# A change to a kernel

A Trainium2 kernel in raw Bass. Each change is traced through the code before it is run; then its result is given, and at the end why.

## The inputs

From the reference program:

~~~python
kernel_name = 'mk_flamingo_gated_d1_seqx_r8_9b2ece'
~~~

The reference program's inputs, by name, type and shape:

~~~text
x: float32 [2, 512, 128]
ctx_1024: float32 [2, 77, 128]
g_xattn: float32 [1]
g_ffn: float32 [1]
L0_xattn_Wq: float32 [128, 128]
L0_xattn_bq: float32 [128]
L0_xattn_Wk: float32 [128, 128]
L0_xattn_bk: float32 [128]
L0_xattn_Wv: float32 [128, 128]
L0_xattn_bv: float32 [128]
L0_ffn_w12: float32 [8, 512, 128]
L0_ffn_w3: float32 [8, 128, 256]
L0_ffn_gate_w: float32 [8, 128]
~~~

## The kernel

This version passes the check below.

~~~python
import concourse.bass as bass
from concourse import mybir
from contextlib import ExitStack
F32 = mybir.dt.float32
F32R = mybir.dt.float32r
U32 = mybir.dt.uint32
ALU = mybir.AluOpType
ACT = mybir.ActivationFunctionType
AX = mybir.AxisListType
P = 128
B = 2
T = 4
TOK = P * T
D = 128
J = 77
E = 8
HALVES = 2 * E
WCOL = 3 * P
EPS = 1e-5
SCALE = float(D) ** -0.5
C_WK, C_CTX, C_BK, C_BQ = 0, D, D + B * J, D + B * J + 1
COLS_A = C_BQ + 1
C_WV, C_GATE, C_GX, C_GF, C_BV = 0, D, D + E, D + E + 1, D + E + 2
COLS_B = C_BV + 1
DX = D + E
C_SUM, C_VAL, C_VG, DS = 0, 1, 1 + D, DX + 1
PIECES = (2, 2, 4, 4, 4)
PIECE_OF = [q for q, n in enumerate(PIECES) for _ in range(n)]
STEPS = B * HALVES
RING = 8
SHORT = 4
SPLIT = 4
PARTS_0 = (1, 1, 2, 4)
PART_OF = [q for q, n in enumerate(PARTS_0) for _ in range(n)]
LOW_BY_VECTOR = STEPS - 1
HIGH_BY_POOL = (0, 1)
HALF_COLS = [slice(0, TOK // 2), slice(TOK // 2, TOK)]
HALF_TILES = [slice(0, T // 2), slice(T // 2, T)]
def hid_done(s):
    if s < 7:
        return 0
    if s <= 11:
        return {7: 1, 8: 3, 9: 5, 10: 6, 11: 8}[s]
    if s <= 16:
        return s - 3
    late = {17: 14, 18: 14, 19: 16, 20: 17, 21: 18, 22: 20, 23: 21, 24: 22, 25: 24, 26: 25, 27: 27}
    return late.get(s, s)
def high_done(s):
    return hid_done(s - 1) if s < 29 else s
def down_done(s):
    if s < 11:
        return 0
    return {11: 1, 12: 2, 13: 4, 14: 5, 15: 7}.get(s, s - 7)
def high_weights_done(s):
    if s < 3:
        return 8
    return min(2 * s + 4, HALVES)
def bring_step(g):
    late = {0: 7, 1: 8, 2: 9, 3: 10, 4: 11, 8: 20, 9: 22, 10: 23, 11: 24, 12: 25, 13: 26, 14: 28, 15: 30}
    return late.get(g, 2 * g + 2)
def bank_of(s):
    return s if s < 3 else (s - 3) % 2
def build(nc, x, params_a, params_q, params_b, weights, out, scratch_0, scratch):
    x_rows = x.rearrange("b (p i) d -> b p i d", i=T)
    out_rows = out.rearrange("b (p i) d -> b p i d", i=T)
    with ExitStack() as ctx:
        def sb(name, shape, dt=F32):
            return ctx.enter_context(nc.sbuf_tensor(name, shape, dt))
        def bank(name):
            return ctx.enter_context(nc.psum_tensor(name, [P, 512], F32))
        def sem(name):
            return ctx.enter_context(nc.semaphore(name))
        par_a = sb("par_a", [P, COLS_A])
        par_q = sb("par_q", [P, D])
        par_b = sb("par_b", [P, COLS_B])
        w_raw = sb("w_raw", [P, HALVES, WCOL])
        w_hi = sb("w_hi", [P, HALVES, WCOL], F32R)
        w_lo = sb("w_lo", [P, HALVES, WCOL], F32R)
        x_in = sb("x_in", [P, B, T, D])
        id_gate = sb("id_gate", [P, DX])
        ident = id_gate[:, 0:D]
        gate_c = id_gate[:, D:DX]
        centre = sb("centre", [P, P])
        zeros_r = sb("zeros_r", [P, P], F32R)
        minus_half = sb("minus_half", [P, T])
        table_load = sb("table_load", [P, T])
        number = sb("number", [P, T, 2, E])
        gates = sb("gates", [P, 2])
        half_gate = sb("half_gate", [P, 2])
        wq_sum = sb("wq_sum", [P, 1])
        wq_centred = sb("wq_centred", [P, D])
        gate_pair = sb("gate_pair", [P, 2, E], F32R)
        k_col = sb("k_col", [P, B * J])
        a_col = sb("a_col", [P, B * J])
        c_all = sb("c_all", [P, B, J])
        v_col = sb("v_col", [P, B * J])
        v_row = sb("v_row", [J, B, DS])
        sc_part = sb("sc_part", [P, T, E])
        stats = sb("stats", [P, 2 * B, T, 6])
        moments = sb("moments", [P, 2 * B, T, 2])
        var_eps = sb("var_eps", [P, 2 * B, T])
        rstd = sb("rstd", [P, 2 * B, T])
        part_sum = sb("part_sum", [P, T])
        part_gap = sb("part_gap", [P, T])
        x_col = sb("x_col", [P, B, TOK])
        sim = sb("sim", [P, B, T, J])
        top = sb("top", [P, B, T])
        e_row = sb("e_row", [P, B, T, J])
        shift_n = sb("shift_n", [P, T])
        e_sum = sb("e_sum", [P, T])
        e_inv = sb("e_inv", [P, B, T])
        e_col = sb("e_col", [J, B, TOK])
        x2 = sb("x2", [P, B, T, D])
        x2_n = sb("x2_n", [P, B, T, D])
        x2_hi = sb("x2_hi", [P, B, TOK], F32R)
        x2_lo = sb("x2_lo", [P, B, TOK], F32R)
        sc = sb("sc", [P, B, T, E])
        diff = sb("diff", [P, B, T])
        half_tanh = sb("half_tanh", [P, B, T])
        p12 = sb("p12", [P, B, T, 2])
        prob = sb("prob", [P, B, E, T])
        prob_t = sb("prob_t", [P, B, P // 4])
        spread_b = sb("spread_b", [P, E, TOK])
        silu = sb("silu", [P, SHORT, TOK])
        glu = sb("glu", [P, RING, TOK])
        hid = sb("hid", [P, SHORT, TOK])
        hid_hi = sb("hid_hi", [P, RING, TOK], F32R)
        hid_lo = sb("hid_lo", [P, RING, TOK], F32R)
        y_col = x_col
        y_rest = x_col[:, 0]
        y_out = x2_n
        H1 = [bank("H1a"), bank("H1b")]
        H2 = [bank("H2a"), bank("H2b")]
        PB = [bank("PBa"), bank("PBb")]
        Y = [bank("Ya"), bank("Yb")]
        H1.append(PB[0])
        H2.append(PB[1])
        def tiles(b_, n=D):
            return b_[:, 0:T * n].rearrange("p (i n) -> p i n", n=n)
        ps_k, ps_a, ps_c, ps_v = H1[0], H1[1], H2[0], H2[1]
        ps_vc, ps_g = H2[1], H2[0][:, 0:E]
        ps_x = [[PB[0], PB[0], Y[1], Y[1]], [Y[1]] * T]
        ps_sim = [[PB[1], Y[0], H1[0], H1[1]], [Y[1]] * T]
        ps_e = [[PB[0], H2[0], PB[0], PB[0]], [Y[1]] * T]
        ps_o = [[PB[1], H2[1], H1[0], H1[1]], [Y[1]] * T]
        ps_og, ps_xg = (Y[0][:, k * T * E:(k + 1) * T * E].rearrange("p (i n) -> p i n", n=E) for k in range(2))
        ps_x2 = [[PB[1], PB[1], PB[0], PB[0]], [Y[1]] * T]
        ps_gate = Y[1]
        room = [Y[b][:, 160:] for b in range(B)]
        best = [r[:, 0:32].rearrange("p (i e) -> p i e", e=E) for r in room]
        which = [r[:, 32:64].bitcast(U32).rearrange("p (i e) -> p i e", e=E) for r in room]
        hot = [r[:, 64:128].rearrange("p (i r e) -> p i r e", r=2, e=E) for r in room]
        pr = [r[:, 128:192].rearrange("p (i r e) -> p i r e", r=2, e=E) for r in room]
        gap_0 = room[0][:, 224:228]
        ps_rest = H1[bank_of(STEPS - 2)]
        ps_fin = [Y[0], H2[bank_of(STEPS - 2)], H1[bank_of(STEPS - 1)]]
        def tile_of(banks, b, i, n=D):
            return tiles(banks[b][i], n)[:, i]
        s_x = [sem("x_landed0"), sem("x_landed1")]
        s_par_a, s_par_q, s_par_b = sem("params_a_landed"), sem("params_q_landed"), sem("params_b_landed")
        s_w = [sem(f"weights_landed{q}") for q in range(len(PIECES))]
        s_out = sem("out_written")
        s_scratch_0, s_spread_0 = sem("probs0_in_scratch"), [sem(f"probs0_spread{q}") for q in range(len(PARTS_0))]
        s_scratch, s_spread = sem("probs_in_scratch"), [sem(f"probs_spread{q}") for q in range(E // 2)]
        s_const, s_zeros, s_gates, s_gp = sem("pool_consts"), sem("zeros_ready"), sem("gates_ready"), sem("gate_weights_ready")
        s_kps, s_k, s_wqs, s_wq = sem("k_psum"), sem("k_ready"), sem("wq_mean_ready"), sem("wq_centred_ready")
        s_aps, s_a, s_cps, s_c = sem("a_psum"), sem("a_ready"), sem("c_psum"), sem("c_ready")
        s_vcps, s_vc, s_vps, s_v = sem("v_columns_psum"), sem("v_columns_ready"), sem("v_psum"), sem("v_ready")
        s_centre, s_gps, s_g = sem("centre_ready"), sem("gate_psum"), sem("gate_ready")
        s_xgps, s_ec1 = sem("x_gate_psum"), sem("exp_columns_ready1")
        s_stats1, s_var1 = sem("x_stats_ready1"), sem("x_variance_steps1")
        s_og, s_inv, s_sc0 = sem("gate_attended_psum"), sem("inverse_sums_ready"), sem("scores_ready0")
        s_chain = sem("vector_chain")
        s_var, s_rstd = sem("variance_ready"), sem("rstd_ready")
        s_xt, s_xc = sem("x_transposed_psum"), sem("x_columns_ready")
        s_sim, s_top, s_exp = sem("sim_psum"), sem("top_ready"), sem("exp_ready")
        s_et, s_ec, s_o = sem("exp_transposed_psum"), sem("exp_columns_ready"), sem("attended_psum")
        s_xn, s_nmr, s_gsc = sem("x2_normed_ready"), sem("minus_mean_rstd_ready"), sem("gate_scores_psum")
        s_x2t, s_xhi, s_xlo = sem("x2_transposed_psum"), sem("x2_hi_ready"), sem("x2_lo_ready")
        s_diff, s_gap = sem("score_gap_ready"), sem("gap_tanh_ready")
        s_p12 = sem("two_probs_ready")
        s_pp = sem("probs_transposed")
        s_h1, s_h2 = sem("h1_psum"), sem("h2_psum")
        s_pb1 = sem("probs_brought_psum")
        s_silu, s_glu, s_hid = sem("silu_ready"), sem("glu_ready"), sem("hidden_ready")
        s_hhi, s_hlo, s_hlo_v = sem("hidden_hi_ready"), sem("hidden_lo_ready"), sem("hidden_lo_ready_vector")
        s_y = sem("y_added")
        s_whi, s_whi_p, s_wlo = sem("w_hi_ready"), sem("w_hi_ready_pool"), sem("w_lo_ready")
        s_yc, s_yt, s_fin = sem("y_columns_ready"), sem("y_transposed_psum"), sem("result_ready")
        block = ctx.enter_context(nc.Block())
        @block.sync
        def _(sp):
            sp.dma_start(x_in[:, 0], x_rows[0]).then_inc(s_x[0], 16)
            sp.dma_start(par_q[:], params_q).then_inc(s_par_q, 16)
            sp.dma_start(x_in[:, 1], x_rows[1]).then_inc(s_x[1], 16)
            for q, n in enumerate(PIECES):
                if q == 1:
                    sp.wait_ge(s_x[1], 16)
                h = sum(PIECES[:q])
                sp.dma_start(w_raw[:, h:h + n], weights[:, h:h + n]).then_inc(s_w[q], 16)
            def store_probs(b, place, landed):
                sp.wait_ge(s_pp, b + 1)
                for q in range(4):
                    sp.dma_start(place.rearrange("e (i q t) -> q (e i) t", i=T, q=4)[q],
                                 prob_t[q * P // 4:(q + 1) * P // 4, b]).then_inc(landed, 16)
                sp.wait_ge(landed, 16 * 4)
            store_probs(0, scratch_0, s_scratch_0)
            for q, n in enumerate(PARTS_0):
                e = sum(PARTS_0[:q])
                sp.dma_start(spread_b[:, e:e + n],
                             scratch_0[e:e + n].unsqueeze(0).broadcast_to([P, n, TOK])).then_inc(s_spread_0[q], 16)
            store_probs(1, scratch, s_scratch)
            for q in range(E // 2):
                sp.wait_ge(s_pb1, 2 * q + 2)
                sp.dma_start(spread_b[:, 2 * q:2 * q + 2],
                             scratch[2 * q:2 * q + 2].unsqueeze(0).broadcast_to([P, 2, TOK])).then_inc(s_spread[q], 16)
            sp.wait_ge(s_fin, 1)
            sp.dma_start(out_rows[0], y_out[:, 0]).then_inc(s_out, 16)
            for half, rows in enumerate(HALF_TILES):
                sp.wait_ge(s_fin, 2 + 2 * half)
                sp.dma_start(out_rows[1][:, rows], y_out[:, 1, rows]).then_inc(s_out, 16)
            sp.wait_ge(s_out, 16 * 3)
        @block.gpsimd
        def _(pool):
            pool.memset(ident, 0.0).then_inc(s_const, 1)
            pool.memset(minus_half[:], -0.5).then_inc(s_const, 1)
            pool.wait_ge(s_const, 2)
            pool.affine_select(out=ident, in_=ident, compare_op=ALU.not_equal, fill=1.0, base=0,
                               pattern=[[-1, P]], channel_multiplier=1).then_inc(s_const, 1)
            pool.iota(number[:], pattern=[[0, T], [0, 2], [1, E]], base=0, channel_multiplier=0,
                      allow_small_or_imprecise_dtypes=True).then_inc(s_const, 1)
            pool.wait_ge(s_const, 3)
            pool.tensor_scalar(centre[:], ident, -1.0 / D, None, ALU.add).then_inc(s_centre, 1)
            def power(k, batch, which_tiles):
                pool.wait_ge(s_var, k + 1)
                pool.tensor_tensor(out=rstd[:, batch, which_tiles], in0=var_eps[:, batch, which_tiles],
                                   in1=minus_half[:, which_tiles], op=ALU.pow).then_inc(s_rstd, 1)
            def w_high(h):
                pool.wait_ge(s_w[PIECE_OF[h]], 16)
                pool.tensor_copy(w_hi[:, h], w_raw[:, h]).then_inc(s_whi_p, 1)
            def w_low(h):
                if h in HIGH_BY_POOL:
                    pool.wait_ge(s_whi_p, HIGH_BY_POOL.index(h) + 1)
                else:
                    pool.wait_ge(s_whi, h + 1 - sum(k < h for k in HIGH_BY_POOL))
                pool.tensor_tensor(out=w_lo[:, h], in0=w_raw[:, h], in1=w_hi[:, h], op=ALU.subtract).then_inc(s_wlo, 1)
            def low_part(s):
                pool.wait_ge(s_hhi, s + 1)
                if s >= RING:
                    pool.wait_ge(s_y, s - RING + 1)
                pool.tensor_tensor(out=hid_lo[:, s % RING], in0=hid[:, s % SHORT], in1=hid_hi[:, s % RING],
                                   op=ALU.subtract).then_inc(s_hlo, 1)
            power(0, 0, slice(0, T))
            for h in range(2):
                w_high(h)
                w_low(h)
            pool.wait_ge(s_stats1, T)
            pool.tensor_tensor(out=part_gap[:], in0=stats[:, 1, :, 1], in1=stats[:, 1, :, 4], op=ALU.subtract).then_inc(s_var1, 1)
            pool.tensor_tensor(out=part_sum[:], in0=stats[:, 1, :, 2], in1=stats[:, 1, :, 5], op=ALU.add).then_inc(s_var1, 1)
            pool.wait_ge(s_var1, 1)
            pool.tensor_tensor(out=part_gap[:], in0=part_gap[:], in1=part_gap[:], op=ALU.mult).then_inc(s_var1, 1)
            pool.wait_ge(s_var1, 2)
            pool.tensor_scalar(part_sum[:], part_sum[:], 1.0 / D, EPS, ALU.mult, ALU.add).then_inc(s_var1, 1)
            pool.wait_ge(s_var1, 3)
            pool.tensor_scalar(part_gap[:], part_gap[:], 0.25, None, ALU.mult).then_inc(s_var1, 1)
            power(1, 2, HALF_TILES[0])
            pool.wait_ge(s_var1, 5)
            pool.tensor_tensor(out=var_eps[:, 1], in0=part_sum[:], in1=part_gap[:], op=ALU.add).then_inc(s_var1, 1)
            pool.wait_ge(s_var1, 6)
            pool.tensor_tensor(out=rstd[:, 1], in0=var_eps[:, 1], in1=minus_half[:], op=ALU.pow).then_inc(s_rstd, 1)
            power(2, 2, HALF_TILES[1])
            pool.wait_ge(s_xn, T)
            w_low(2)
            pool.wait_ge(s_gates, 1)
            pool.tensor_scalar(half_gate[:, 0:1], gates[:, 1:2], 0.5, None, ALU.mult).then_inc(s_gp, 1)
            pool.tensor_scalar(half_gate[:, 1:2], gates[:, 1:2], -0.5, None, ALU.mult).then_inc(s_gp, 1)
            gate_w = par_b[:, C_GATE:C_GATE + E]
            pool.wait_ge(s_par_b, 16)
            pool.tensor_copy(gate_pair[:, 0], gate_w).then_inc(s_gp, 1)
            pool.wait_ge(s_gp, 3)
            pool.tensor_tensor(out=gate_pair[:, 1], in0=gate_w, in1=gate_pair[:, 0], op=ALU.subtract).then_inc(s_gp, 1)
            for h in range(3, 14):
                if h == 12:
                    power(3, 3, slice(0, T))
                w_low(h)
            for h in range(14, HALVES):
                low_part(h - 14)
                w_low(h)
            for s in range(2, 6):
                low_part(s)
            for s in range(6, STEPS):
                if s != LOW_BY_VECTOR:
                    low_part(s)
        @block.scalar
        def _(act):
            act.dma_start(par_a[:], params_a).then_inc(s_par_a, 16)
            act.dma_start(par_b[:], params_b).then_inc(s_par_b, 16)
            act.wait_ge(s_const, 2)
            act.activation(table_load[:], minus_half[:], ACT.Exp)
            def w_high(h):
                act.wait_ge(s_w[PIECE_OF[h]], 16)
                act.activation(w_hi[:, h], w_raw[:, h], ACT.Copy).then_inc(s_whi, 1)
            def x_columns(b, k, cols):
                act.wait_ge(s_xt, k + 1)
                act.activation(x_col[:, b, cols], ps_x[b][2 * k % T][:, cols], ACT.Copy).then_inc(s_xc, 1)
            def exps(b, i, tops):
                act.wait_ge(s_top, tops)
                act.activation(e_row[:, b, i], sim[:, b, i], ACT.Exp, bias=top[:, b, i:i + 1]).then_inc(s_exp, 1)
            def exp_columns(b, k, first, n):
                cols = slice(first * P, (first + n) * P)
                act.wait_ge(s_et, k + 1)
                act.activation(e_col[:, b, cols], ps_e[b][first][0:J, cols], ACT.Copy).then_inc(s_ec, 1)
            def x2_high(b, k, cols):
                act.wait_ge(s_x2t, k + 1)
                act.activation(x2_hi[:, b, cols], ps_x2[b][2 * k % T][:, cols], ACT.Copy).then_inc(s_xhi, 1)
            def gap(b):
                act.wait_ge(s_diff, b + 1)
                act.activation(half_tanh[:, b], diff[:, b], ACT.Tanh, scale=-0.5).then_inc(s_gap, 1)
                act.wait_ge(s_gp, 2)
                act.wait_ge(s_gap, b + 1)
                for r in range(2):
                    act.activation(p12[:, b, :, r], half_tanh[:, b], ACT.Identity, bias=half_gate[:, 0:1],
                                   scale=half_gate[:, 1 - r:2 - r]).then_inc(s_p12, 1)
            def bring(g):
                e = g % E
                act.wait_ge(s_spread[e // 2] if g >= E else s_spread_0[PART_OF[e]], 16)
                if g < 2:
                    act.wait_ge(s_glu, 3)
                else:
                    act.wait_ge(s_hid, 2 * g - 2)
                act.activation(PB[g % 2][:], spread_b[:, e], ACT.Copy).then_inc(s_pb1, 1)
            act.wait_ge(s_par_q, 16)
            act.activation(wq_centred[:], par_q[:], ACT.Copy, scale=-1.0 / D, accum_out=wq_sum[:]).then_inc(s_wqs, 1)
            act.wait_ge(s_kps, 1)
            act.activation(k_col[:], ps_k[:, 0:B * J], ACT.Identity, bias=par_a[:, C_BK:C_BK + 1]).then_inc(s_k, 1)
            x_columns(0, 0, HALF_COLS[0])
            act.wait_ge(s_par_b, 16)
            act.activation(gates[:], par_b[:, C_GX:C_GX + 2], ACT.Tanh).then_inc(s_gates, 1)
            act.wait_ge(s_aps, 1)
            act.activation(a_col[:], ps_a[:, 0:B * J], ACT.Copy, scale=SCALE).then_inc(s_a, 1)
            act.wait_ge(s_cps, 1)
            act.activation(c_all[:].rearrange("p b j -> p (b j)"), ps_c[:, 0:B * J], ACT.Copy, scale=SCALE).then_inc(s_c, 1)
            x_columns(0, 1, HALF_COLS[1])
            act.wait_ge(s_vcps, 1)
            act.activation(v_col[:], ps_vc[:, 0:B * J], ACT.Identity, bias=par_b[:, C_BV:C_BV + 1]).then_inc(s_vc, 1)
            act.wait_ge(s_gps, 1)
            act.activation(gate_c, ps_g, ACT.Copy).then_inc(s_g, 1)
            exps(0, 0, 1)
            exps(0, 1, 2)
            exp_columns(0, 0, 0, 1)
            exp_columns(0, 1, 1, 1)
            exps(0, 2, 3)
            exps(0, 3, 4)
            exp_columns(0, 2, 2, 2)
            x_columns(1, 2, slice(0, TOK))
            w_high(2)
            w_high(3)
            x2_high(0, 0, HALF_COLS[0])
            for h in range(4, 8):
                w_high(h)
            x2_high(0, 1, HALF_COLS[1])
            exps(1, 0, T + 1)
            exps(1, 1, T + 1)
            exps(1, 2, T + 2)
            exps(1, 3, T + 2)
            act.activation(table_load[:], minus_half[:], ACT.Silu)
            def silu_step(s):
                act.wait_ge(s_h1, s + 1)
                if s >= SHORT:
                    act.wait_ge(s_glu, s - SHORT + 1)
                act.activation(silu[:, s % SHORT], H1[bank_of(s)][:], ACT.Silu).then_inc(s_silu, 1)
            def hidden_high(s):
                act.wait_ge(s_hid, s + 1)
                if s >= RING:
                    act.wait_ge(s_y, s - RING + 1)
                act.activation(hid_hi[:, s % RING], hid[:, s % SHORT], ACT.Copy).then_inc(s_hhi, 1)
            for s in range(STEPS):
                silu_step(s)
                for g in range(HALVES):
                    if bring_step(g) == s:
                        bring(g)
                if s == 1:
                    gap(0)
                if s < 9:
                    for j in range(high_done(s - 1) if s else 0, high_done(s) if s else 0):
                        hidden_high(j)
                for h in range(high_weights_done(s - 1), high_weights_done(s)):
                    w_high(h)
                if s >= 9:
                    for j in range(high_done(s - 1), high_done(s)):
                        hidden_high(j)
                if s in (9, 10):
                    act.wait_ge(s_nmr, 1)
                    for i in range(2 * (s - 9), 2 * (s - 9) + 2):
                        act.activation(x2_n[:, 1, i], x2[:, 1, i], ACT.Identity, bias=shift_n[:, i:i + 1],
                                       scale=rstd[:, 3, i:i + 1]).then_inc(s_xn, 1)
                if s == 13:
                    x2_high(1, 2, slice(0, TOK))
                if s == 15:
                    gap(1)
                if s == 24:
                    act.wait_ge(s_y, HALVES)
                    act.activation(y_col[:, 0], Y[0][:], ACT.Copy).then_inc(s_yc, 1)
            for j in range(high_done(STEPS - 1), STEPS):
                hidden_high(j)
            act.wait_ge(s_y, STEPS - SPLIT + 1)
            act.activation(y_col[:, 1], Y[1][:], ACT.Copy).then_inc(s_yc, 1)
            act.wait_ge(s_yt, 1)
            act.wait_ge(s_y, STEPS - SPLIT + 2)
            act.activation(y_rest[:, HALF_COLS[1]], ps_rest[:, HALF_COLS[1]], ACT.Copy).then_inc(s_yc, 1)
        @block.vector
        def _(dve):
            links = [0]
            def note(instruction):
                links[0] += 1
                instruction.then_inc(s_chain, 1)
            def all_noted():
                dve.wait_ge(s_chain, links[0])
            def chain(instruction):
                note(instruction)
                all_noted()
            dve.memset(zeros_r[:].bitcast(F32), 0.0).then_inc(s_zeros, 1)
            dve.memset(v_row[:, :, C_SUM:C_SUM + 1], 1.0).then_inc(s_zeros, 1)
            def part_stats(k, i, rows):
                note(dve.bn_stats(stats[:, k, i], rows))
            def variances(k, which_tiles):
                all_noted()
                for i in range(which_tiles.start, which_tiles.stop):
                    note(dve.bn_aggr(moments[:, k, i], stats[:, k, i]))
                all_noted()
                dve.tensor_scalar(var_eps[:, k, which_tiles], moments[:, k, which_tiles, 1], EPS, None, ALU.add).then_inc(s_var, 1)
            def sim_tile(b, i):
                note(dve.scalar_tensor_tensor(out=sim[:, b, i], in0=tile_of(ps_sim, b, i, J),
                                              scalar=rstd[:, b, i:i + 1], in1=c_all[:, b], op0=ALU.mult, op1=ALU.add))
            def top_tiles(b, which_tiles, link):
                dve.wait_ge(s_chain, link)
                dve.tensor_reduce(top[:, b, which_tiles], sim[:, b, which_tiles], AX.X, ALU.max,
                                  negate=True).then_inc(s_top, 1)
            def inverse_tile(i):
                dve.wait_ge(s_o, i + 1)
                dve.reciprocal(e_inv[:, 0, i:i + 1], ps_o[0][i][:, C_SUM:C_SUM + 1]).then_inc(s_inv, 1)
            def inverses_1():
                dve.wait_ge(s_exp, 2 * T)
                chain(dve.reduce_sum(e_sum[:], e_row[:, 1], AX.X))
                dve.reciprocal(e_inv[:, 1], e_sum[:]).then_inc(s_inv, 1)
                dve.wait_ge(s_inv, T + 1)
            def residual_tile(b, i):
                if b == 0:
                    dve.wait_ge(s_inv, i + 1)
                rows = ps_o[0][i][:, C_VAL:C_VG] if b == 0 else tile_of(ps_o, b, i)
                note(dve.scalar_tensor_tensor(out=x2[:, b, i], in0=rows, scalar=e_inv[:, b, i:i + 1], in1=x_in[:, b, i],
                                              op0=ALU.mult, op1=ALU.add))
            def exp_columns_1():
                dve.wait_ge(s_et, 4)
                dve.tensor_copy(e_col[:, 1], ps_e[1][0][0:J]).then_inc(s_ec1, 1)
            def scores_0():
                dve.wait_ge(s_og, 1)
                dve.wait_ge(s_xgps, 1)
                chain(dve.tensor_tensor(sc_part[:], ps_og, e_inv[:, 0].unsqueeze(2).broadcast_to([P, T, E]), ALU.mult))
                dve.tensor_tensor(sc[:, 0], sc_part[:], ps_xg, ALU.add).then_inc(s_sc0, 1)
            def normalise_half(half):
                dve.wait_ge(s_rstd, 2 + 2 * half)
                for i in range(2 * half, 2 * half + 2):
                    dve.tensor_scalar(x2_n[:, 0, i], x2[:, 0, i], moments[:, B, i, 0:1], rstd[:, B, i:i + 1],
                                      ALU.subtract, ALU.mult).then_inc(s_xn, 1)
            def x2_low(b, k, cols):
                dve.wait_ge(s_xhi, k + 1)
                dve.tensor_tensor(x2_lo[:, b, cols], ps_x2[b][2 * k % T][:, cols], x2_hi[:, b, cols].bitcast(F32),
                                  ALU.subtract).then_inc(s_xlo, 1)
            def best_two(b):
                if b == 1:
                    dve.wait_ge(s_gsc, 1)
                    pair = tiles(ps_gate, 2 * E).rearrange("p i (r e) -> p i e r", e=E)
                    note(dve.tensor_reduce(sc[:, 1], pair, AX.X, ALU.add))
                    all_noted()
                else:
                    dve.wait_ge(s_sc0, 1)
                for i in range(T):
                    note(dve.max(best[b][:, i], sc[:, b, i]))
                all_noted()
                if b == 0:
                    chain(dve.tensor_reduce(gap_0, best[0][:, :, 0:2], AX.X, ALU.subtract))
                    dve.tensor_tensor(diff[:, 0], gap_0, rstd[:, B], ALU.mult).then_inc(s_diff, 1)
                else:
                    dve.tensor_reduce(diff[:, 1], best[1][:, :, 0:2], AX.X, ALU.subtract).then_inc(s_diff, 1)
            def places(b):
                for i in range(T):
                    note(dve.max_index(which[b][:, i], best[b][:, i], sc[:, b, i]))
            def places_as_ones(b):
                all_noted()
                note(dve.tensor_tensor(hot[b], number[:], which[b][:, :, 0:2].unsqueeze(3).broadcast_to([P, T, 2, E]),
                                       ALU.is_equal))
            def probabilities(b):
                dve.wait_ge(s_p12, 2 * b + 2)
                all_noted()
                chain(dve.tensor_tensor(pr[b], hot[b], p12[:, b].unsqueeze(3).broadcast_to([P, T, 2, E]), ALU.mult))
                both = pr[b].rearrange("p i r e -> p i e r")
                chain(dve.tensor_reduce(prob[:, b].rearrange("p e i -> p i e"), both, AX.X, ALU.add))
                dve.transpose(prob_t[:, b], prob[:, b].rearrange("p e i -> p (e i)")).then_inc(s_pp, 1)
            def glu_step(s):
                dve.wait_ge(s_silu, s + 1)
                dve.wait_ge(s_h2, s + 1)
                if s >= RING:
                    dve.wait_ge(s_hid, s - RING + 1)
                dve.tensor_tensor(glu[:, s % RING], silu[:, s % SHORT], H2[bank_of(s)][:], ALU.mult).then_inc(s_glu, 1)
            def hidden_step(s):
                dve.wait_ge(s_glu, s + 1)
                dve.wait_ge(s_pb1, s // 2 + 1)
                if s >= SHORT:
                    dve.wait_ge(s_hlo, s - SHORT + 1)
                dve.tensor_tensor(hid[:, s % SHORT], glu[:, s % RING], PB[s // 2 % 2][:], ALU.mult).then_inc(s_hid, 1)
            all_tiles = slice(0, T)
            dve.wait_ge(s_x[0], 16)
            for i in range(T):
                part_stats(0, i, x_in[:, 0, i])
            dve.wait_ge(s_par_q, 16)
            dve.wait_ge(s_wqs, 1)
            dve.tensor_scalar(wq_centred[:], par_q[:], wq_sum[:], None, ALU.add).then_inc(s_wq, 1)
            variances(0, all_tiles)
            dve.wait_ge(s_x[1], 16)
            for i in range(T):
                dve.bn_stats(stats[:, 1, i], x_in[:, 1, i]).then_inc(s_stats1, 1)
            dve.wait_ge(s_c, 1)
            dve.wait_ge(s_rstd, 1)
            dve.wait_ge(s_sim, 1)
            sim_tile(0, 0)
            dve.wait_ge(s_sim, 2)
            sim_tile(0, 1)
            top_tiles(0, slice(0, 1), links[0] - 1)
            top_tiles(0, slice(1, 2), links[0])
            dve.wait_ge(s_sim, 3)
            sim_tile(0, 2)
            dve.wait_ge(s_sim, 4)
            sim_tile(0, 3)
            dve.wait_ge(s_gates, 1)
            dve.wait_ge(s_vps, 1)
            dve.tensor_scalar(v_row[:, :, C_VAL:C_VAL + DX], ps_v[0:J, 0:B * DX].rearrange("p (b n) -> p b n", n=DX), gates[0:J, 0:1],
                              None, ALU.mult).then_inc(s_v, 1)
            top_tiles(0, slice(2, 3), links[0] - 1)
            top_tiles(0, slice(3, 4), links[0])
            for i in range(2):
                inverse_tile(i)
                residual_tile(0, i)
            dve.wait_ge(s_chain, links[0] - 1)
            part_stats(B, 0, x2[:, 0, 0])
            dve.wait_ge(s_chain, links[0] - 1)
            part_stats(B, 1, x2[:, 0, 1])
            variances(B, HALF_TILES[0])
            inverse_tile(2)
            inverse_tile(3)
            residual_tile(0, 2)
            residual_tile(0, 3)
            all_noted()
            normalise_half(0)
            part_stats(B, 2, x2[:, 0, 2])
            part_stats(B, 3, x2[:, 0, 3])
            variances(B, HALF_TILES[1])
            x2_low(0, 0, HALF_COLS[0])
            dve.wait_ge(s_rstd, 3)
            dve.wait_ge(s_sim, 5)
            sim_tile(1, 0)
            sim_tile(1, 1)
            first_sims = links[0]
            normalise_half(1)
            top_tiles(1, HALF_TILES[0], first_sims)
            sim_tile(1, 2)
            sim_tile(1, 3)
            top_tiles(1, HALF_TILES[1], links[0])
            x2_low(0, 1, HALF_COLS[1])
            scores_0()
            dve.wait_ge(s_const, 4)
            best_two(0)
            exp_columns_1()
            places(0)
            for s in range(STEPS):
                if s >= 28:
                    hidden_step(s - 1)
                glu_step(s)
                if s == 0:
                    places_as_ones(0)
                if s == 1:
                    probabilities(0)
                if s == 2:
                    inverses_1()
                if s == 3:
                    dve.wait_ge(s_o, 5)
                    for i in range(T):
                        residual_tile(1, i)
                if s == 4:
                    all_noted()
                    for i in range(T):
                        part_stats(B + 1, i, x2[:, 1, i])
                if s == 5:
                    variances(B + 1, all_tiles)
                if s == 13:
                    x2_low(1, 2, slice(0, TOK))
                for j in range(hid_done(s - 1) if s else 0, hid_done(s) if s < 28 else 0):
                    hidden_step(j)
                if s == 8:
                    dve.wait_ge(s_rstd, 5)
                    dve.scalar_tensor_tensor(out=shift_n[:], in0=moments[:, B + 1, :, 0], scalar=-1.0, in1=rstd[:, B + 1],
                                             op0=ALU.mult, op1=ALU.mult).then_inc(s_nmr, 1)
                if s == 15:
                    best_two(1)
                    places(1)
                    places_as_ones(1)
                if s == 16:
                    probabilities(1)
                if s == 26:
                    dve.wait_ge(s_yt, 1)
                    dve.tensor_tensor(y_out[:, 0], x2[:, 0], tiles(ps_fin[0]), ALU.add).then_inc(s_fin, 1)
            hidden_step(STEPS - 1)
            s = LOW_BY_VECTOR
            dve.wait_ge(s_hhi, s + 1)
            dve.wait_ge(s_y, s - RING + 1)
            dve.tensor_tensor(hid_lo[:, s % RING], hid[:, s % SHORT], hid_hi[:, s % RING].bitcast(F32),
                              ALU.subtract).then_inc(s_hlo_v, 1)
            dve.wait_ge(s_yt, 2)
            for rows in HALF_TILES:
                dve.tensor_tensor(y_out[:, 1, rows], x2[:, 1, rows], tiles(ps_fin[1])[:, rows], ALU.add).then_inc(s_fin, 1)
            dve.wait_ge(s_yt, 3)
            dve.wait_ge(s_fin, 3)
            dve.tensor_tensor(y_out[:, 1, rows], y_out[:, 1, rows], tiles(ps_fin[2])[:, rows], ALU.add).then_inc(s_fin, 1)
        @block.tensor
        def _(pe):
            def keep_warm(passes, bank_):
                zeros = zeros_r[:].unsqueeze(1).broadcast_to([P, TOK // P, P])
                for _ in range(passes):
                    pe.matmul(tiles(bank_), zeros_r[:], zeros, start=True, stop=True)
            def x_transpose(b, i):
                return pe.transpose(tile_of(ps_x, b, i), x_in[:, b, i], ident)
            def score(b, i):
                return pe.matmul(tile_of(ps_sim, b, i, J), x_col[:, b, i * P:(i + 1) * P],
                                 a_col[:, b * J:(b + 1) * J], start=True, stop=True)
            def exp_transpose(b, i):
                return pe.transpose(tile_of(ps_e, b, i)[0:J], e_row[:, b, i], ident)
            def attend(b, i):
                rows = ps_o[0][i][:, C_SUM:C_VG] if b == 0 else tile_of(ps_o, b, i)
                return pe.matmul(rows, e_col[:, b, i * P:(i + 1) * P], v_row[:, b, C_SUM if b == 0 else C_VAL:C_VG],
                                 start=True, stop=True)
            def attend_gate(b, i):
                return pe.matmul(ps_og[:, i], e_col[:, b, i * P:(i + 1) * P], v_row[:, b, C_VG:DS], start=True, stop=True)
            def x_gate(b, i):
                return pe.matmul(ps_xg[:, i], x_col[:, b, i * P:(i + 1) * P], gate_c, start=True, stop=True)
            def x2_transpose(b, i):
                pe.wait_ge(s_xn, b * T + i + 1)
                return pe.transpose(tile_of(ps_x2, b, i), x2_n[:, b, i], ident)
            def gate_scores():
                for i in range(T):
                    gate = tiles(ps_gate, 2 * E)[:, i]
                    cols = slice(i * P, (i + 1) * P)
                    pe.matmul(gate, x2_hi[:, 1, cols], gate_pair[:].rearrange("p r e -> p (r e)"), start=True, stop=False)
                    last = pe.matmul(gate[:, 0:E], x2_lo[:, 1, cols], gate_pair[:, 0], start=False, stop=True)
                return last
            def up_part(s, part, low, x_part, cols=slice(0, TOK), start=False, stop=False):
                b, h = divmod(s, HALVES)
                bank_ = (H1, H2)[part][bank_of(s)]
                weights_ = (w_lo if low else w_hi)[:, h, part * P:(part + 1) * P]
                return pe.matmul(bank_[:, cols], weights_, x_part[:, b, cols], start=start, stop=stop,
                                 skip_group_check=True)
            def up(s):
                b, h = divmod(s, HALVES)
                if b == 0:
                    pe.wait_ge(s_wlo, h + 1)
                if s == HALVES:
                    pe.wait_ge(s_xlo, 3)
                if s >= 3:
                    pe.wait_ge(s_glu, s - 2 if s < 5 else s - 1)
                for part, ready in enumerate((s_h1, s_h2)):
                    rest = slice(0, TOK)
                    if s == 2 and part == 1:
                        up_part(s, part, True, x2_hi, HALF_COLS[0], stop=True)
                        rest = HALF_COLS[1]
                    up_part(s, part, False, x2_hi, rest, start=True)
                    up_part(s, part, False, x2_lo, rest)
                    up_part(s, part, True, x2_hi, rest, stop=True).then_inc(ready, 1)
            def down(s, cols=slice(0, TOK), rest=False):
                b, h = divmod(s, HALVES)
                bank_ = ps_rest if rest else Y[b]
                first = s == STEPS - SPLIT if rest else h == 0
                w3 = slice(2 * P, 3 * P)
                if s == LOW_BY_VECTOR:
                    pe.wait_ge(s_hlo_v, 1)
                else:
                    pe.wait_ge(s_hlo, s + 1)
                pe.matmul(bank_[:, cols], w_hi[:, h, w3], hid_hi[:, s % RING, cols], start=first, stop=False,
                          skip_group_check=True)
                pe.matmul(bank_[:, cols], w_hi[:, h, w3], hid_lo[:, s % RING, cols], start=False, stop=False,
                          skip_group_check=True)
                return pe.matmul(bank_[:, cols], w_lo[:, h, w3], hid_hi[:, s % RING, cols], start=False, stop=True,
                                 skip_group_check=True)
            def y_transposes(k, columns, rows):
                pe.wait_ge(s_yc, k + 1)
                for i in range(rows.start, rows.stop):
                    last = pe.transpose(tiles(ps_fin[k])[:, i], columns[:, i * P:(i + 1) * P], ident)
                last.then_inc(s_yt, 1)
            pe.wait_ge(s_zeros, 1)
            keep_warm(6, Y[0])
            ctx_col = par_a[:, C_CTX:C_CTX + B * J]
            pe.wait_ge(s_par_a, 16)
            pe.matmul(ps_k[:, 0:B * J], par_a[:, C_WK:C_WK + D], ctx_col, start=True, stop=True).then_inc(s_kps, 1)
            pe.wait_ge(s_const, 3)
            pe.wait_ge(s_x[0], 16)
            x_transpose(0, 0)
            x_transpose(0, 1).then_inc(s_xt, 1)
            x_transpose(0, 2)
            pe.wait_ge(s_k, 1)
            pe.wait_ge(s_wq, 1)
            pe.matmul(ps_a[:, 0:B * J], wq_centred[:], k_col[:], start=True, stop=True).then_inc(s_aps, 1)
            pe.matmul(ps_c[:, 0:B * J], par_a[:, C_BQ:C_BQ + 1].broadcast_to([P, P]), k_col[:],
                      start=True, stop=True).then_inc(s_cps, 1)
            x_transpose(0, 3).then_inc(s_xt, 1)
            pe.wait_ge(s_par_b, 16)
            pe.matmul(ps_vc[:, 0:B * J], par_b[:, C_WV:C_WV + D], ctx_col, start=True, stop=True).then_inc(s_vcps, 1)
            pe.wait_ge(s_xc, 1)
            pe.wait_ge(s_a, 1)
            for i in range(2):
                score(0, i).then_inc(s_sim, 1)
            pe.wait_ge(s_centre, 1)
            pe.wait_ge(s_c, 1)
            pe.matmul(ps_g, centre[:], par_b[:, C_GATE:C_GATE + E], start=True, stop=True).then_inc(s_gps, 1)
            pe.wait_ge(s_xc, 2)
            for i in range(2, T):
                score(0, i).then_inc(s_sim, 1)
            pe.wait_ge(s_g, 1)
            pe.wait_ge(s_vc, 1)
            for b in range(B):
                last = pe.matmul(ps_v[0:J, b * DX:(b + 1) * DX], v_col[:, b * J:(b + 1) * J], id_gate[:],
                                 start=True, stop=True)
            last.then_inc(s_vps, 1)
            def exp_transpose_0(i):
                pe.wait_ge(s_exp, i + 1)
                return exp_transpose(0, i)
            exp_transpose_0(0).then_inc(s_et, 1)
            exp_transpose_0(1).then_inc(s_et, 1)
            keep_warm(2, Y[1])
            pe.wait_ge(s_zeros, 2)
            pe.wait_ge(s_v, 1)
            for i in range(2):
                pe.wait_ge(s_ec, i + 1)
                attend(0, i).then_inc(s_o, 1)
            exp_transpose_0(2)
            exp_transpose_0(3).then_inc(s_et, 1)
            pe.wait_ge(s_x[1], 16)
            for i in range(T):
                last = x_transpose(1, i)
            last.then_inc(s_xt, 1)
            keep_warm(1, H1[1])
            pe.wait_ge(s_ec, 3)
            attend(0, 2).then_inc(s_o, 1)
            attend(0, 3).then_inc(s_o, 1)
            keep_warm(1, PB[0])
            for i in range(T):
                last = attend_gate(0, i)
            last.then_inc(s_og, 1)
            pe.wait_ge(s_xc, 3)
            for i in range(T):
                last = score(1, i)
            last.then_inc(s_sim, 1)
            keep_warm(1, PB[0])
            x2_transpose(0, 0)
            x2_transpose(0, 1).then_inc(s_x2t, 1)
            keep_warm(2, PB[0])
            first, second = HALF_COLS
            pe.wait_ge(s_wlo, 1)
            pe.wait_ge(s_xhi, 1)
            for part in range(2):
                up_part(0, part, False, x2_hi, first, start=True)
                up_part(0, part, True, x2_hi, first)
            pe.wait_ge(s_wlo, 2)
            for part in range(2):
                up_part(1, part, False, x2_hi, first, start=True)
                up_part(1, part, True, x2_hi, first)
            pe.wait_ge(s_xlo, 1)
            for part in range(2):
                up_part(0, part, False, x2_lo, first, stop=True)
                up_part(1, part, False, x2_lo, first, stop=True)
            pe.wait_ge(s_whi, 1)
            up_part(2, 1, False, x2_hi, first, start=True)
            up_part(2, 1, False, x2_lo, first)
            x2_transpose(0, 2)
            x2_transpose(0, 3).then_inc(s_x2t, 1)
            for i in range(T):
                last = x_gate(0, i)
            last.then_inc(s_xgps, 1)
            pe.wait_ge(s_xhi, 2)
            for part in range(2):
                up_part(0, part, False, x2_hi, second, start=True)
                up_part(0, part, True, x2_hi, second)
            for part in range(2):
                up_part(1, part, False, x2_hi, second, start=True)
                up_part(1, part, True, x2_hi, second)
            pe.wait_ge(s_xlo, 2)
            for part, ready in enumerate((s_h1, s_h2)):
                up_part(0, part, False, x2_lo, second, stop=True).then_inc(ready, 1)
            for part, ready in enumerate((s_h1, s_h2)):
                up_part(1, part, False, x2_lo, second, stop=True).then_inc(ready, 1)
            for s in range(STEPS):
                if s == 2:
                    pe.wait_ge(s_exp, 2 * T)
                    for i in range(T):
                        last = exp_transpose(1, i)
                    last.then_inc(s_et, 1)
                if s == 3:
                    pe.wait_ge(s_ec1, 1)
                    for i in range(T):
                        last = attend(1, i)
                    last.then_inc(s_o, 1)
                if s >= 2:
                    up(s)
                for j in range(down_done(s - 1) if s else 0, down_done(s)):
                    down(j).then_inc(s_y, 1)
                if s == 12:
                    for i in range(T):
                        last = x2_transpose(1, i)
                    last.then_inc(s_x2t, 1)
                if s == 14:
                    pe.wait_ge(s_xlo, 3)
                    pe.wait_ge(s_gp, 4)
                    gate_scores().then_inc(s_gsc, 1)
                if s == 25:
                    y_transposes(0, y_col[:, 0], slice(0, T))
            for s in range(down_done(STEPS - 1), STEPS - SPLIT):
                down(s).then_inc(s_y, 1)
            for s in range(STEPS - SPLIT, STEPS):
                last = down(s, HALF_COLS[0])
            last.then_inc(s_y, 1)
            pe.wait_ge(s_glu, STEPS)
            for s in range(STEPS - SPLIT, STEPS):
                last = down(s, HALF_COLS[1], rest=True)
                if s == STEPS - 2:
                    y_transposes(1, y_col[:, 1], slice(0, T))
            last.then_inc(s_y, 1)
            y_transposes(2, y_rest, HALF_TILES[1])
def kernel(x, ctx_1024, g_xattn, g_ffn, L0_xattn_Wq, L0_xattn_bq, L0_xattn_Wk, L0_xattn_bk, L0_xattn_Wv,
           L0_xattn_bv, L0_ffn_w12, L0_ffn_w3, L0_ffn_gate_w):
    import numpy as np
    import concourse.bacc as bacc
    from concourse.bass_utils import run_bass_kernel_spmd
    keys = [
        L0_xattn_Wk, np.reshape(np.transpose(ctx_1024, (2, 0, 1)), (D, B * J)),
        np.reshape(L0_xattn_bk, (D, 1)), np.reshape(L0_xattn_bq, (D, 1)),
    ]
    others = [
        L0_xattn_Wv, np.transpose(L0_ffn_gate_w),
        np.broadcast_to(np.reshape(g_xattn, (1, 1)), (D, 1)), np.broadcast_to(np.reshape(g_ffn, (1, 1)), (D, 1)),
        np.reshape(L0_xattn_bv, (D, 1)),
    ]
    w12 = np.reshape(L0_ffn_w12, (E, 2, 2, P, D))
    w12 = np.transpose(w12, (4, 0, 2, 1, 3))
    w3 = np.transpose(np.reshape(L0_ffn_w3, (E, D, 2, P)), (3, 0, 2, 1))
    weights = np.concatenate([np.reshape(w12, (P, HALVES, 2 * P)), np.reshape(w3, (P, HALVES, P))], axis=2)
    arrays = {
        "x": np.ascontiguousarray(x),
        "params_a": np.ascontiguousarray(np.concatenate(keys, axis=1)),
        "params_q": np.ascontiguousarray(np.transpose(L0_xattn_Wq)),
        "params_b": np.ascontiguousarray(np.concatenate(others, axis=1)),
        "weights": np.ascontiguousarray(weights),
    }
    nc = bacc.Bacc("TRN2", target_bir_lowering=False, num_devices=1)
    aps = [nc.dram_tensor(name, a.shape, mybir.dt.from_np(a.dtype), kind="ExternalInput").ap()
           for name, a in arrays.items()]
    out = nc.dram_tensor("out", (B, TOK, D), F32, kind="ExternalOutput").ap()
    scratch = nc.dram_tensor("scratch", (E, TOK), F32, kind="Internal").ap()
    scratch_0 = nc.dram_tensor("scratch_0", (E, TOK), F32, kind="Internal").ap()
    build(nc, *aps, out, scratch_0, scratch)
    result = run_bass_kernel_spmd(nc, [arrays], core_ids=[0])
    return result.results[0]["out"]
~~~

## The check

Each version is built for the chip and then run in the instruction-level simulator with its race detector on. The run must end, and the outputs must be finite and agree with the reference within bounds. A version can fail by a data race, a semaphore race, a deadlock, NaN or inf, wrong values, a read of memory that it has not written, or a refusal by the build. The simulator fills memory that was never written with NaN and refuses most reads of bytes that still belong to an earlier tile.

## Change 1, to the kernel above

~~~diff
--- before.py
+++ after.py
@@ -143,7 +143,7 @@
         ps_sim = [[PB[1], Y[0], H1[0], H1[1]], [Y[1]] * T]
         ps_e = [[PB[0], H2[0], PB[0], PB[0]], [Y[1]] * T]
         ps_o = [[PB[1], H2[1], H1[0], H1[1]], [Y[1]] * T]
-        ps_og, ps_xg = (Y[0][:, k * T * E:(k + 1) * T * E].rearrange("p (i n) -> p i n", n=E) for k in range(2))
+        ps_xg = Y[0][:, 0:T * E].rearrange("p (i n) -> p i n", n=E)
         ps_x2 = [[PB[1], PB[1], PB[0], PB[0]], [Y[1]] * T]
         ps_gate = Y[1]
         room = [Y[b][:, 160:] for b in range(B)]
@@ -169,7 +169,7 @@
         s_centre, s_gps, s_g = sem("centre_ready"), sem("gate_psum"), sem("gate_ready")
         s_xgps, s_ec1 = sem("x_gate_psum"), sem("exp_columns_ready1")
         s_stats1, s_var1 = sem("x_stats_ready1"), sem("x_variance_steps1")
-        s_og, s_inv, s_sc0 = sem("gate_attended_psum"), sem("inverse_sums_ready"), sem("scores_ready0")
+        s_scp, s_inv, s_sc0 = sem("gate_attended_scaled"), sem("inverse_sums_ready"), sem("scores_ready0")
         s_chain = sem("vector_chain")
         s_var, s_rstd = sem("variance_ready"), sem("rstd_ready")
         s_xt, s_xc = sem("x_transposed_psum"), sem("x_columns_ready")
@@ -280,9 +280,8 @@
             pool.wait_ge(s_gp, 3)
             pool.tensor_tensor(out=gate_pair[:, 1], in0=gate_w, in1=gate_pair[:, 0], op=ALU.subtract).then_inc(s_gp, 1)
             for h in range(3, 14):
-                if h == 12:
-                    power(3, 3, slice(0, T))
                 w_low(h)
+            power(3, 3, slice(0, T))
             for h in range(14, HALVES):
                 low_part(h - 14)
                 w_low(h)
@@ -352,8 +351,15 @@
             exps(0, 2, 3)
             exps(0, 3, 4)
             exp_columns(0, 2, 2, 2)
+            def gate_attended(i):
+                act.wait_ge(s_inv, i + 1)
+                act.activation(sc_part[:, i], ps_o[0][i][:, C_VG:DS], ACT.Identity, scale=e_inv[:, 0, i:i + 1]).then_inc(s_scp, 1)
+            gate_attended(0)
             x_columns(1, 2, slice(0, TOK))
+            gate_attended(1)
             w_high(2)
+            gate_attended(2)
+            gate_attended(3)
             w_high(3)
             x2_high(0, 0, HALF_COLS[0])
             for h in range(4, 8):
@@ -376,12 +382,14 @@
                 act.activation(hid_hi[:, s % RING], hid[:, s % SHORT], ACT.Copy).then_inc(s_hhi, 1)
             for s in range(STEPS):
                 silu_step(s)
+                if s == 8:
+                    hidden_high(0)
                 for g in range(HALVES):
                     if bring_step(g) == s:
                         bring(g)
                 if s == 1:
                     gap(0)
-                if s < 9:
+                if s < 8:
                     for j in range(high_done(s - 1) if s else 0, high_done(s) if s else 0):
                         hidden_high(j)
                 for h in range(high_weights_done(s - 1), high_weights_done(s)):
@@ -454,9 +462,8 @@
                 dve.wait_ge(s_et, 4)
                 dve.tensor_copy(e_col[:, 1], ps_e[1][0][0:J]).then_inc(s_ec1, 1)
             def scores_0():
-                dve.wait_ge(s_og, 1)
+                dve.wait_ge(s_scp, T)
                 dve.wait_ge(s_xgps, 1)
-                chain(dve.tensor_tensor(sc_part[:], ps_og, e_inv[:, 0].unsqueeze(2).broadcast_to([P, T, E]), ALU.mult))
                 dve.tensor_tensor(sc[:, 0], sc_part[:], ps_xg, ALU.add).then_inc(s_sc0, 1)
             def normalise_half(half):
                 dve.wait_ge(s_rstd, 2 + 2 * half)
@@ -580,17 +587,17 @@
                     places_as_ones(0)
                 if s == 1:
                     probabilities(0)
-                if s == 2:
+                if s == 3:
                     inverses_1()
-                if s == 3:
+                if s == 4:
                     dve.wait_ge(s_o, 5)
                     for i in range(T):
                         residual_tile(1, i)
-                if s == 4:
+                if s == 5:
                     all_noted()
                     for i in range(T):
                         part_stats(B + 1, i, x2[:, 1, i])
-                if s == 5:
+                if s == 6:
                     variances(B + 1, all_tiles)
                 if s == 13:
                     x2_low(1, 2, slice(0, TOK))
@@ -635,11 +642,9 @@
             def exp_transpose(b, i):
                 return pe.transpose(tile_of(ps_e, b, i)[0:J], e_row[:, b, i], ident)
             def attend(b, i):
-                rows = ps_o[0][i][:, C_SUM:C_VG] if b == 0 else tile_of(ps_o, b, i)
-                return pe.matmul(rows, e_col[:, b, i * P:(i + 1) * P], v_row[:, b, C_SUM if b == 0 else C_VAL:C_VG],
+                rows = ps_o[0][i][:, C_SUM:DS] if b == 0 else tile_of(ps_o, b, i)
+                return pe.matmul(rows, e_col[:, b, i * P:(i + 1) * P], v_row[:, b, C_SUM:DS] if b == 0 else v_row[:, b, C_VAL:C_VG],
                                  start=True, stop=True)
-            def attend_gate(b, i):
-                return pe.matmul(ps_og[:, i], e_col[:, b, i * P:(i + 1) * P], v_row[:, b, C_VG:DS], start=True, stop=True)
             def x_gate(b, i):
                 return pe.matmul(ps_xg[:, i], x_col[:, b, i * P:(i + 1) * P], gate_c, start=True, stop=True)
             def x2_transpose(b, i):
@@ -750,17 +755,16 @@
             attend(0, 2).then_inc(s_o, 1)
             attend(0, 3).then_inc(s_o, 1)
             keep_warm(1, PB[0])
-            for i in range(T):
-                last = attend_gate(0, i)
-            last.then_inc(s_og, 1)
             pe.wait_ge(s_xc, 3)
             for i in range(T):
                 last = score(1, i)
             last.then_inc(s_sim, 1)
             keep_warm(1, PB[0])
+            pe.wait_ge(s_scp, T)
             x2_transpose(0, 0)
             x2_transpose(0, 1).then_inc(s_x2t, 1)
-            keep_warm(2, PB[0])
+            keep_warm(1, PB[0])
+            x_gate(0, 0)
             first, second = HALF_COLS
             pe.wait_ge(s_wlo, 1)
             pe.wait_ge(s_xhi, 1)
@@ -780,7 +784,7 @@
             up_part(2, 1, False, x2_lo, first)
             x2_transpose(0, 2)
             x2_transpose(0, 3).then_inc(s_x2t, 1)
-            for i in range(T):
+            for i in range(1, T):
                 last = x_gate(0, i)
             last.then_inc(s_xgps, 1)
             pe.wait_ge(s_xhi, 2)
~~~

### Trace

1. Hunks in order.
   - `ps_og` goes. `ps_xg` moves to `Y[0]` columns 0:32.
   - `s_og` becomes `s_scp`.
   - Pool: `power(3, 3, ...)` moves from before `w_low(12)` to after `w_low(13)`.
   - ACT: four `gate_attended(i)` read columns 129:137 of `ps_o[0][i]` (`PB[1]`, `H2[1]`, `H1[0]`, `H1[1]`) and write `sc_part[:, i]`.
   - ACT: `hidden_high(0)` is explicit at s=8, and the early loop is cut to s<8.
   - DVE: `scores_0` waits `s_scp` and loses its multiply and chain.
   - DVE: `inverses_1`, the batch 1 residuals, stats and variances each move one step later.
   - PE: `attend(0, i)` widens to `C_SUM:DS`. `attend_gate` goes and a wait for `s_scp` 4 is added. One `keep_warm` becomes `x_gate(0, 0)`, and the later `x_gate` loop starts at 1.

2. Shapes. DX=136, DS=137, C_VG=129. `attend(0, i)` writes `ps_o[0][i][:, 0:137]` from `v_row[:, 0, 0:137]`, which is 137 fp32 columns within a 512-column bank. Column 0 of `v_row` is the memset of 1.0 (`s_zeros` 2). Columns 1:137 come from the `tensor_scalar` into `C_VAL:C_VAL + DX`, covered by `s_v` 1. PE waits for both. The output `sc_part[:, i]` is [128, 8], matching `C_VG:DS`. ACT may read PSUM and write SBUF, and a [P,1] scale on Identity already has a form in `gap`. Operands are legal.

3. Can the wider output damage live data? `PB[1]` held sim tile 0 in columns 0:77, already overwritten before by columns 0:129. `H2[1]` held `ps_v`, and its DVE reader increments `s_v`, which PE waits for. `H1[0]` and `H1[1]` held sim tiles at 154:231 and 231:308, outside 0:137; their reads precede the `s_top`, `s_exp` and `s_ec` chain. Nothing live is hit.

4. Is each bank kept until ACT has read it? After the attends, and before `pe.wait_ge(s_scp, T)`, PE writes only `PB[0]` (two `keep_warm`) and `Y[1]` (`score(1, i)`). `keep_warm(1, H1[1])` comes before `attend(0, 3)`. The first overwrite of `PB[1]` is `x2_transpose(0, 0)`, and of `H1`/`H2` the `up_part` calls. All follow the `s_scp` 4 wait. The DVE reads are covered by `s_xn`, because `normalise_half(0)` follows `all_noted()` after all four residuals. That write-after-read closes at the new wait.

5. Producer side for ACT. `gate_attended(i)` waits `s_inv` i+1. `inverse_tile(i)` waits `s_o` i+1 before it increments `s_inv`, so both `e_inv` and the matmul output are complete. Only DVE increments `s_inv`, one per tile with i=0..3 in order. The fifth increment comes from `inverses_1`, whose wait for T+1 still holds. Only ACT increments `s_scp`, and the waits ask for the full 4. No other increment can meet them.

6. Can ACT and DVE touch one bank together? After `s_inv` reaches i+1, DVE `residual_tile(0, i)` reads columns 1:129 of `ps_o[0][i]` and ACT reads 129:137 of the same bank. Nothing orders these two reads. The Trainium skill's PSUM page says ScalarE and VectorE on one bank × quadrant collide on silicon, reads against reads included, even at disjoint columns. So the suspicion stays open as a hardware hazard. For i=0 and i=1 ACT first passes `exp_columns(0, 2, 2, 2)`, which depends on later transposes. For i=2, `gate_attended(2)` waits for 3 while DVE goes on to `inverse_tile(3)` and `residual_tile(0, 2)`, so overlap on `H1[0]` is possible. Neither access writes, and the bytes are disjoint, so an ordinary race over data has no conflicting pair. Whether the check's bank rule counts two reads is not in the printed lines.

7. `Y[0]`. `x_gate(0, 0)` writes columns 0:8. It needs `gate_c` (`s_g` 1 waited) and `x_col[:, 0]` (`s_xc` 2 waited). The earlier DVE read of sim tile 1 in `Y[0]` finishes before `s_xn` 2, which PE waited for. `x_gate(0, 1..3)` each use start=True on disjoint columns, which clears bits but not data, so columns 0:8 survive. `s_xgps` comes from the last of them, and the page on TensorE gives matmul completion in program order. DVE touches `room[0]` only after `scores_0`. Closed.

8. `scores_0` without its chain: it reads `sc_part` after `s_scp` 4 and `ps_xg` after `s_xgps` 1. `best_two(0)` waits `s_sc0` 1 and calls `all_noted()` before its reduce. The removed wait protected only `sc_part`. The `links` counts are built at trace time, so one note fewer shifts both sides. The value is still e·v_gate times e_inv, plus the x gate.

9. Deadlock around the new waits. ACT `gate_attended(0)` needs `attend(0, 0)`, which needs `s_ec` 1, earlier on ACT. `x_columns(1, 2, ...)` needs `s_xt` 3, issued before `attend(0, 2)`. `gate_attended(2)` and `(3)` need `s_o` 3 and 4, which need `s_ec` 3 (issued before `gate_attended(0)`), and DVE's `variances(B, HALF_TILES[0])`, which waits only for its own chain. PE's `s_scp` wait therefore clears, then `s_x2t` 1, `s_xhi` 1 and `x2_low(0, 0)`. No cycle.

10. Pool move. `w_low(12)` and `w_low(13)` need `s_whi` 11 and 12. `high_weights_done` gives 14 at s=5, so ACT converts up to weight 13 by then. `power(3)` waits `s_var` 4, now made by DVE at s=6. `glu_step(6)` needs `up(6)` with `s_wlo` 7 and `s_glu` 5, both already supplied. DVE at s=8 waits `s_rstd` 5, which pool then delivers. `low_part(0)` follows, and the first wait for `s_hlo` is `hidden_step(4)` at s=9. No cycle.

11. DVE shifts. s=3: `inverses_1`, needing `s_exp` 8. s=4: `s_o` 5 from PE at s=3, then residuals that use `e_inv[:, 1]`, already waited for. s=5: `all_noted()` then stats. s=6: variances. s=8: `shift_n` reads moments after `s_rstd` 5. ACT reads `x2[:, 1]` at s=9 after `s_nmr`. PE next writes `Y[1]` at s=12 after `s_xn`, well past the residual reads.

12. `hidden_high`. `high_done(8)` = `hid_done(7)` = 1 and `high_done(7)` = 0. The explicit `hidden_high(0)` supplies exactly j=0, and s=9 resumes at 1. It now precedes `bring(1)`: its wait `s_hid` 1 needs `hidden_step(0)` on DVE at s=7, which needs `s_pb1` 1 from `bring(0)` at ACT s=7. `bring(1)` is needed only by `hidden_step(2)`, at DVE s=8. The `s_hhi` count stays one per step. No cycle.

13. Weighing. Data, counts and progress all close. The riskiest new access is ACT's read of `ps_o[0][i][:, C_VG:DS]`. Against overwriting it is closed by `pe.wait_ge(s_scp, T)`; against DVE's simultaneous read of the same bank it is unordered. If the check counts two reads on a bank as a conflict, that is the first failure. As no byte is written there, the forecast leans to a pass.

Verdict before the run: it passes the check (chance of passing: 75 in 100).

### Result

The version failed with a data race.

~~~text
PsumBankConflict: PSUM bank conflict (core 0): Activation READ(PBb) and the earlier DVE READ(PBb) both use PSUM bank 5, partitions 0-31, and nothing orders them: the earlier instruction is DVE instruction #27 and engine Activation is only synchronized with DVE instructions through #26.
Prior Instruction I-645 : DVE TensorScalarPtr wait:S[inverse_sums_ready]>=1 out=[dt.float32@x2_set:[[1024, 128], [1, 128]]] in=[dt.float32@PBb_set+1:[[512, 128], [1, 128]], dt.float32@e_inv_set:[[8, 128], [1, 1]], dt.float32@x_in_set:[[1024, 128], [1, 128]]] op0=AluOpType.mult reverse0=False op1=AluOpType.add reverse1=False apply_transpose=False is_tensor_scalar_addr=False is_scalar_tensor_tensor=True is_tensor_tensor_scan=False negate_second_output=False  update:S[vector_chain]++1
Current Instruction I-292 : ACT Activation wait:S[inverse_sums_ready]>=1 out=[dt.float32@sc_part_set:[[32, 128], [1, 8]]] in=[dt.float32@PBb_set+129:[[512, 128], [1, 8]], 0, dt.float32@e_inv_set:[[8, 128], [1, 1]], 0] func=ActivationFunctionType.Identity  update:S[gate_attended_scaled]++1
~~~

## Trying a fix

Step 6 already found this fault: `residual_tile(0, 0)` (I-645, DVE #27) and `gate_attended(0)` (I-292) both wait only for `s_inv` 1, then read PBb, bank 5. ACT is synchronized only through DVE #26. Each residual must follow ACT's read.

~~~diff
--- before.py
+++ after.py
@@ -456,4 +456,5 @@
                 if b == 0:
                     dve.wait_ge(s_inv, i + 1)
+                    dve.wait_ge(s_scp, i + 1)
                 rows = ps_o[0][i][:, C_VAL:C_VG] if b == 0 else tile_of(ps_o, b, i)
                 note(dve.scalar_tensor_tensor(out=x2[:, b, i], in0=rows, scalar=e_inv[:, b, i:i + 1], in1=x_in[:, b, i],
~~~

All four banks now go reciprocal, ACT read, residual, through `s_inv` and `s_scp`. The new risk is a cycle: ACT reaches `gate_attended(0)` after `s_et` 3, whose tops DVE issues earlier; `gate_attended(2)` needs `s_inv` 3, issued before `residual_tile(0, 2)`. `s_scp` rises only on ACT, in tile order. The later batch 1 shifts could still hide a second fault, but their retraced counts close. Chance of passing: 88 in 100.

The patched version passed the check.

The run found no conflict with the order reciprocal, ACT read, residual on all four banks; the patched version was not run on a chip. The patch cures the fault. "Each residual must follow ACT's read" is too strong: either order would do, so `gate_attended(i)` could instead wait for the residual's count of `s_chain`; that form was not run. DVE gives up running its residuals ahead of ACT's earlier work, such as `exp_columns(0, 2, 2, 2)` and `w_high(2)`.

## Why change 1 failed

The rule of the PSUM page that step 6 cites decides the case, and the check applies it to two reads. Before the change, `attend_gate` put the gate columns in `Y[0]`, and DVE alone read the attended banks before PE overwrote them.

On a chip, overlapping reads would raise `PSUM_COLLISION`, status 1004, and return mostly wrong data. Whether they overlap on silicon was not run.

The trace in hindsight. Step 6 found the pair and the rule, yet step 13 set them aside with "As no byte is written there, the forecast leans to a pass". That assumed a conflict needs a write. The printed check names a data race and does not say whether a bank conflict counts, but the page used in step 6 includes reads against reads at disjoint columns. Two waits on the same `s_inv` value with nothing ordering the readers therefore spoke for a failure before the run.

Step 6 also leaned on timing. It noted that for i=0 and i=1 ACT first passes `exp_columns(0, 2, 2, 2)`, and called overlap possible for i=2. That call depends on PE's transposes, not on DVE's residual, so it does not order the two reads; the message names tile 0. Step 5 checked only that the producer had finished, not what the other consumer of the same semaphore does next.

The counts in steps 9 to 12 agree with the code on recount, and the patched version passed with those hunks in place. Step 12 is too narrow where it says that `bring(1)` is needed only by `hidden_step(2)`: `hidden_step(3)` and the first `sp.wait_ge(s_pb1, 2 * q + 2)` also wait for `s_pb1` 2, but both come later and make no cycle.

To carry over. When a change gives a second engine an access to a PSUM bank, look for waits, direct or through a chain, that order it against every access by another engine to that bank and quadrant. Disjoint columns and two reads do not excuse a missing order, and sharing the producer's semaphore does not order the two readers.
